# A change to a kernel

A Trainium2 kernel in raw Bass. Each change is traced through the code before it is run; then its result is given, and at the end why.

## The inputs

From the reference program:

~~~python
kernel_name = 'mk_gps_d2_gnn_r16_e8c618'
~~~

The reference program's inputs, by name, type and shape:

~~~text
x: float32 [3125, 256]
src: int32 [100000]
dst: int32 [100000]
edge_type_64: int32 [100000]
edge_weight: float32 [100000]
edge_weight_n2: float32 [100000]
L0_gnn_query_emb: float32 [256]
L0_gnn_Wq: float32 [256, 256]
L0_gnn_bq: float32 [256]
L0_gnn_Wk: float32 [256, 256]
L0_gnn_bk: float32 [256]
L0_gnn_Wv: float32 [256, 256]
L0_gnn_bv: float32 [256]
L0_gnn_rel_w: float32 [64, 64]
L0_gnn_Wo: float32 [256, 256]
L0_gnn_bo: float32 [256]
L0_gnn_gamma: float32 [256]
L0_gnn_beta: float32 [256]
L0_mix_Wq: float32 [4, 256, 256]
L0_mix_Wk: float32 [4, 256, 256]
L0_mix_Wv: float32 [4, 256, 256]
L0_mix_Wo: float32 [4, 256, 256]
L0_mix_bo: float32 [4, 256]
L0_mix_ln1_g: float32 [4, 256]
L0_mix_ln1_b: float32 [4, 256]
L0_mix_W1: float32 [4, 256, 1024]
L0_mix_b1: float32 [4, 1024]
L0_mix_W2: float32 [4, 1024, 256]
L0_mix_b2: float32 [4, 256]
L0_mix_ln2_g: float32 [4, 256]
L0_mix_ln2_b: float32 [4, 256]
L0_ffn_gate_w: float32 [256, 16]
L0_ffn_gate_b: float32 [16]
L0_ffn_w1: float32 [16, 256, 512]
L0_ffn_w2: float32 [16, 256, 512]
L0_ffn_w3: float32 [16, 512, 256]
L1_gnn_gamma: float32 [256]
L1_gnn_beta: float32 [256]
L1_gnn_W_in: float32 [256, 256]
L1_gnn_b_in: float32 [256]
L1_gnn_W_out: float32 [256, 256]
L1_gnn_b_out: float32 [256]
L1_gnn_W_x2i: float32 [512, 512]
L1_gnn_b_x2i: float32 [512]
L1_gnn_W_h2h: float32 [256, 512]
L1_mix_Wqkv: float32 [1536, 256]
L1_mix_Wout: float32 [256, 512]
L1_mix_bout: float32 [256]
L1_ffn_attention_mask: float32 [8, 1, 1, 256]
L1_ffn_wr: float32 [256, 1]
L1_ffn_br: float32 [1]
L1_ffn_w1: float32 [256, 1024]
L1_ffn_b1: float32 [1024]
L1_ffn_w2: float32 [1024, 256]
L1_ffn_b2: float32 [256]
~~~

## The kernel

This version passes the check below. Parts that the changes do not touch are left out, as marked.

~~~python
import struct
import concourse.bass as bass
from concourse import mybir
from contextlib import ExitStack
F32 = mybir.dt.float32
BF16 = mybir.dt.bfloat16
I32 = mybir.dt.int32
ALU = mybir.AluOpType
ACT = mybir.ActivationFunctionType
AX = mybir.AxisListType
ds = bass.ds
N = 3125
D = 256
P = 128
NT = -(-N // P)
TAIL = N - (NT - 1) * P
NU = 4
E = 100000
EP = 125
EC = E // EP
LAYERS = 4
# ... lines 22 to 28 stand in the diff
NP = NT * P
CELLS = NP * NP
# ... lines 31 to 33 left out
HEADS, HD, NREL = 4, 64, 64
NX, HX, TOP = 16, 512, 2
# ... lines 36 to 38 left out
def need(eng, sem, value):
    if not isinstance(value, int) or value > 0:
        eng.wait_ge(sem, value)
def steps(eng, count, unroll, lag, step, peel=1):
    for u in range(peel * unroll):
        step(u // unroll, u % unroll)
    with eng.Fori(peel, count // unroll) as i:
        for u in range(unroll):
            step(i, u)
    for u in range(count % unroll + lag):
        step(count // unroll, u)
def tile(i, u, k, unroll, count):
    t, r = i * unroll + (u - k), (u - k) % unroll
    return not isinstance(t, int) or 0 <= t < count, t, r
def uses(i, u, k, unroll, ring):
    v = u - k
    return (i + v // unroll) * (unroll // ring) + (v % unroll) // ring
def at(t):
    return ds(t, 1)
class LinAtt:
# ... lines 59 to 63 left out
        sb = lambda name, shape, dt=F32: k.sb(c, "l_" + name, shape, dt)
# ... lines 65 to 100 left out
    def on_dve(self, dve, T, q, u):
# ... lines 102 to 116 left out
        if (q, u) == (3, 0):
            dve.wait_ge(self.s_sq, T + 1)
            dve.tensor_reduce(va[:, :], self.SQ[:, :, :].rearrange("p j (h d) -> p (j h) d", h=LH), AX.X, ALU.add).then_inc(self.s_va, 1)
# ... lines 120 to 132 left out
    def on_act(self, act, T, q):
# ... lines 134 to 139 left out
        if q == 3:
            act.wait_ge(self.s_va, T + 1)
            act.activation(self.va[:, :], self.va[:, :], ACT.Sqrt, scale=1.0 / self.LD, bias=self.k.eps[:, :]).then_inc(self.s_sd, 1)
# ... lines 143 to 160 left out
    def finish_dve(self, dve):
        chunks = lambda x: x.rearrange("p (c n) -> p c n", c=2)
        dve.wait_ge(self.s_bd, 1)
        dve.tensor_tensor(self.CD[:, :, :], self.DOT[:, :].rearrange("p (c n) -> p c n", c=self.LC),
                          self.bd[:, :].unsqueeze(1).to_broadcast([P, self.LC, P]), ALU.mult).then_inc(self.s_cd, 1)
# ... lines 166 to 184 left out
        for ch in range(2):
# ... lines 186 to 188 left out
class Kernel:
# ... lines 190 to 193 left out
    def sb(self, ctx, name, shape, dt=F32):
        return ctx.enter_context(self.nc.sbuf_tensor(name, shape, dt))
# ... lines 196 to 265 left out
    def norm_x(self):
        nc, a, XN, RES = self.nc, self.a, self.XN, self.RES
        z_tail, s_in, s_st, s_sd, s_xn = (self.sem(f"x_{x}") for x in ("z", "in", "st", "sd", "xn"))
        with ExitStack() as c:
            X = self.sb(c, "x_X", [P, NT, D])
            st = self.sb(c, "x_stats", [P, NT, 6])
            mean, rstd = self.sb(c, "x_mean", [P, NT]), self.sb(c, "x_rstd", [P, NT])
            with nc.Block() as block:
                @block.sync
                def _(sp):
                    sp.wait_ge(z_tail, 1)
                    sp.dma_start(X[:, 0:NT - 1, :], a["x"][0:(NT - 1) * P, :].rearrange("(t p) d -> p t d", p=P)).then_inc(s_in, 16)
                    sp.dma_start(X[0:TAIL, NT - 1, :], a["x"][(NT - 1) * P:N, :]).then_inc(s_in, 16)
                @block.vector
                def _(dve):
                    dve.memset(X[:, NT - 1, :], 0.0).then_inc(z_tail, 1)
# ... lines 282 to 293 left out
                def _(act):
                    act.wait_ge(s_st, 1)
                    act.activation(rstd[:, :], rstd[:, :], ACT.Sqrt, bias=self.eps[:, :]).then_inc(s_sd, 1)
# ... lines 297 to 302 left out
    def sort_edges(self):
# ... lines 304 to 311 left out
        HC = 50
# ... lines 313 to 317 left out
        with ExitStack() as c:
# ... lines 319 to 321 left out
            CF, CROW = self.CELL, sb("crow", [P, 2, 4 * P])
# ... lines 323 to 340 left out
            with nc.Block() as block:
                @block.sync
                def _(sp):
                    for dst, x in ((DI, "dst"), (SI, "src"), (TI, "edge_type_64")):
                        sp.dma_start(dst[0:EP, 0:EC], a[x].rearrange("(p e) -> p e", p=EP)).then_inc(s_in, 16)
# ... lines 346 to 574 left out
    def place_pairs(self, pool, count):
        for _ in range(count):
            if self.placed < EC:
                i = self.placed
                need(pool, self.s_sc, 16 * i)
                pool.indirect_dma_start(self.pairs, bass.IndirectOffsetOnAxis(self.FARC[:, i:i + 1].bitcast(I32), 0),
                                        self.REC[:, i, 0:4].bitcast(F32), None, compute_op=ALU.add).then_inc(self.s_sc, 16)
                self.placed += 1
    def project(self):
# ... lines 584 to 589 left out
        with ExitStack() as c:
            W = self.sb(c, "p_W", [P, 2, 3 * D])
            bias = self.sb(c, "p_bias", [P, 3, D])
# ... lines 593 to 607 left out
                    def step(i, u):
                        on, t, r = tile(i, u, 1, NU, NT)
                        if on:
                            sp.wait_ge(s_kv, t + 1)
                            sp.dma_start(self.kv_tab[ds(t * P, P), :].rearrange("p (j d) -> p j d", j=2), kv[:, r % 2, :, :]).then_inc(s_out[r % 2], 16)
# ... lines 613 to 646 left out
                    def step(i, u):
                        on, t, r = tile(i, u, 0, NU, NT)
                        if on:
                            b = r % 2
                            act.wait_ge(s_tr, t + 1)
                            need(act, s_mm, t - 1)
                            act.activation(rowT[:, b, 0, :], pt[b][:, 0, :], ACT.Identity, bias=q01[:, 0:1])
                            act.activation(rowT[:, b, 1, :], pt[b][:, 1, :], ACT.Identity, bias=q01[:, 1:2]).then_inc(s_tt, 1)
# ... lines 655 to 679 left out
    def att_rows(self, keep):
# ... lines 681 to 689 left out
        with ExitStack() as c:
# ... lines 691 to 704 left out
            sums = [x[:, 0:HEADS * (HD + 1)] for x in pa]
# ... lines 706 to 711 left out
                    def step(i, u):
                        on, t, r = tile(i, u, 0, UB, RB)
                        if on and r % HB2 == 0:
                            h = r // HB2
                            need(sp, s_q, t - HB2)
                            sp.dma_start(dlb[:, h, :, :], self.dl_tab[ds(t * P, HB2 * P)].partition_broadcast(P)).then_inc(s_bc[h], 16)
                            sp.dma_start(tyb[:, h, :, :], self.ty_tab[ds(t * (ROW * P), HB2 * ROW * P)].partition_broadcast(NREL)).then_inc(s_bc[h], 16)
                        on, t, r = tile(i, u, 6, UB, RB)
                        if on:
                            sp.wait_ge(s_ev, t + 1)
                            sp.dma_start(self.row_tab[ds(t * P, P), :], arow[:, r, :]).then_inc(s_out[r], 16)
# ... lines 723 to 852 left out
    def att_nodes(self):
# ... lines 854 to 861 left out
        NR = SW // ROW
        with ExitStack() as c:
            sb = lambda name, shape, dt=F32: self.sb(c, "n_" + name, shape, dt)
            AR, oh = sb("AR", [P, 2, UB, HW]), sb("oh", [P, UB, P])
            MT, SCN = sb("MT", [P, HEADS, NR]), sb("SCN", [P, 2, HEADS, NR])
# ... lines 867 to 869 left out
            W = sb("W", [P, RB, HEADS])
# ... lines 871 to 875 left out
            with nc.Block() as block:
                @block.sync
                def _(sp):
                    def step(i, u):
                        on, t, r = tile(i, u, 0, 2 * UB, RB)
                        if on and r % UB == 0:
                            need(sp, s_pv, t - UB)
                            sp.dma_start(AR[:, r // UB, :, :], self.row_tab[ds(t * P, UB * P), :].rearrange("(t p) d -> p t d", p=P)).then_inc(s_ld[r // UB], 16)
                    steps(sp, RB, 2 * UB, 0, step)
                @block.gpsimd
                def _(pool):
                    self.place_pairs(pool, 15)
                    pool.wait_ge(s_w, 1)
                    def step(i, u):
                        on, t, r = tile(i, u, 0, 2 * UB, RB)
                        if on:
                            if r % UB == 0:
                                pool.wait_ge(s_ld[r // UB], i * 16 + 16)
                            x = AR[:, r // UB, r % UB, :].rearrange("p (h d) -> p h d", h=HEADS)
                            pool.tensor_tensor(x, x, W[:, at(t), :].squeeze(1).unsqueeze(2).to_broadcast([P, HEADS, HD + 1]), ALU.mult).then_inc(s_sc, 1)
# ... lines 896 to 898 left out
                def _(dve):
# ... lines 900 to 941 left out
                    dve.tensor_tensor(MT[:, :, :], SCN[:, 0, :, :], SCN[:, 1, :, :], ALU.max).then_inc(s_top, 1)
# ... lines 943 to 950 left out
                    def step(i, u):
# ... lines 952 to 954 left out
                        if on:
                            need(dve, s_pv, t - (UB - 1))
                            dve.tensor_scalar(oh[:, r % UB, :], self.iota_t[:, 0:P], self.DLC[:, at(t)], None, ALU.is_equal).then_inc(s_oh, 1)
# ... lines 958 to 996 left out
                    def step(i, u):
                        on, t, r = tile(i, u, 1, 2 * UB, RB)
                        if on:
                            pe.wait_ge(s_oh, t + 1)
                            pe.wait_ge(s_sc, t + 1)
                            need(pe, s_acc, t - 1)
                            pe.matmul(pv[r % 2], oh[:, r % UB, :], AR[:, r // UB, r % UB, :], start=True, stop=True).then_inc(s_pv, 1)
                    steps(pe, RB, 2 * UB, 1, step)
    def att_out(self):
# ... lines 1006 to 1011 left out
        with ExitStack() as c:
            sb = lambda name, shape, dt=F32: self.sb(c, "o_" + name, shape, dt)
            pb = lambda name, shape, dt=F32: self.pb(c, "o_" + name, shape, dt)
            X, VS = sb("X", [P, NT, D]), sb("VS", [P, NT, D])
# ... lines 1016 to 1022 left out
            with nc.Block() as block:
                @block.sync
                def _(sp):
                    sp.dma_start(W[:, :, :], a["L0_gnn_Wo"].rearrange("(c p) f -> p c f", p=P)).then_inc(s_in, 16)
                    for j, x in enumerate(("bo", "gamma", "beta")):
                        sp.dma_start(vec[:, j, :], a[f"L0_gnn_{x}"].partition_broadcast(P)).then_inc(s_in, 16)
                    sp.dma_start(VS[:, :, :], self.kv_tab[:, D:].rearrange("(t p) d -> p t d", p=P)).then_inc(s_in, 16)
                    sp.wait_ge(s_x, 1)
                    sp.dma_start(X[:, 0:NT - 1, :], a["x"][0:(NT - 1) * P, :].rearrange("(t p) d -> p t d", p=P)).then_inc(s_x, 16)
                    sp.dma_start(X[0:TAIL, NT - 1, :], a["x"][(NT - 1) * P:N, :]).then_inc(s_x, 16)
                @block.gpsimd
                def _(pool):
# ... lines 1035 to 1039 left out
                    with pool.Fori(0, NT) as t:
                        pool.tensor_tensor(RES[:, at(t), :], RES[:, at(t), :], X[:, at(t), :], ALU.add).then_inc(s_xr, 1)
                    self.place_pairs(pool, 22)
                @block.vector
                def _(dve):
                    dve.memset(X[:, NT - 1, :], 0.0).then_inc(s_x, 1)
# ... lines 1046 to 1084 left out
                def _(act):
                    def step(i, u):
                        on, t, r = tile(i, u, 0, NU, NT)
                        if on:
                            b = r % 2
                            act.wait_ge(s_tr, t + 1)
                            need(act, s_mm, t - 1)
                            act.activation(rowT[:, b, :, :], pt[b][:, :, :], ACT.Copy).then_inc(s_tt, 1)
                    steps(act, NT, NU, 0, step)
                    act.wait_ge(s_st, 1)
                    act.activation(rstd[:, :], rstd[:, :], ACT.Sqrt, bias=self.eps[:, :]).then_inc(s_sd, 1)
# ... lines 1096 to 1115 left out
    def mix0(self):
        nc, a, H = self.nc, self.a, self.RES
        MH, MD, FF, FC, GT = 8, 32, 1024, 8, 5
        SCALE = MD ** -0.25
        NG, GH = NT // GT, GT * P // 2
        n = self.sem
        names = ("w", "wf", "st", "sd", "row", "tr", "tt", "mm", "qk", "v", "cm", "cmt", "dg", "cmb", "kd", "ek", "cx", "cn", "ct", "ctt", "m", "ms",
                 "qd", "qe", "qr", "qtr", "qt", "y", "h", "st2", "sd2", "frow", "ftr", "ftt", "u", "gel", "fy", "fh",
                 "c0", "c1", "dE", "dP", "dV")
        S = {x: n("m_" + x) for x in names}
        s = lambda x: S[x]
        with ExitStack() as c:
# ... lines 1128 to 1130 left out
            g1, b1, g2, b2, bf = (sb(x, [P, k]) for x, k in (("g1", 2), ("b1", 2), ("g2", 2), ("b2", 2), ("bf", FC)))
# ... lines 1132 to 1134 left out
            QK = sb("QK", [P, NT, 2 * D])
# ... lines 1136 to 1142 left out
            flat = VX[:, :, :, :].rearrange("p t c n -> p (t c n)")
            W1 = flat[:, 0:2 * FF].rearrange("p (c f) -> p c f", c=2)
# ... lines 1145 to 1160 stand in the diff
                @block.gpsimd
                def _(pool):
# ... lines 1163 to 1171 left out
                        dve.bn_stats(st[:, at(t), :], H[:, at(t), :])
            for layer in range(LAYERS):
# ... lines 1174 to 1180 stand in the diff
                            self.place_pairs(pool, 1)
                    @block.sync
                    def _(sp):
                        w = lambda x: a["L0_mix_" + x]
                        for j, x in enumerate(("Wq", "Wk", "Wv")):
                            sp.dma_start(Wqkv[:, :, j * D:(j + 1) * D], w(x)[at(layer), :, :].squeeze(0).rearrange("(c p) f -> p c f", p=P)).then_inc(s("w"), 16)
                        for dst, x in ((g1, "ln1_g"), (b1, "ln1_b"), (g2, "ln2_g"), (b2, "ln2_b"), (bf, "b1")):
                            sp.dma_start(dst[:, :], w(x)[at(layer), :].squeeze(0).rearrange("(c p) -> p c", p=P)).then_inc(s("w"), 16)
# ... lines 1189 to 1201 stand in the diff
                        self.finish_stats(dve, st, mean[:, :], rstd[:, :], NT).then_inc(s("st"), 1)
                        dve.memset(CM[:, :], -BIG)
# ... lines 1204 to 1208 left out
                        def step(i, u):
                            on, t, r = tile(i, u, 0, NU, NT)
                            if on:
# ... lines 1212 to 1217 stand in the diff
                                dve.tensor_copy(VX[:, at(t), :, 0:P], pv[r % 2].rearrange("p (c n) -> p c n", c=2)).then_inc(s("v"), 1)
                                rows = slice(0, TAIL if isinstance(t, int) and t == NT - 1 else P)
# ... lines 1220 to 1225 stand in the diff
                        dve.drain()
# ... lines 1227 to 1230 left out
                        dve.tensor_copy(CMB[:, :], banks[2][:, 0:D])
                        dve.drain()
                        def step(i, u):
                            on, t, r = tile(i, u, 0, NU, NT)
                            if on:
                                need(dve, s("ek"), t - 1)
                                dve.tensor_tensor(KD[:, r % 2, :], QK[:, at(t), D:], CMB[:, :], ALU.subtract).then_inc(s("kd"), 1)
                                dve.tensor_tensor(H[:, at(t), :], H[:, at(t), :], brow[:, 0, :], ALU.add)
# ... lines 1239 to 1249 left out
                        dve.tensor_copy(M[:, :, :], banks[2][:, :].rearrange("p (c n) -> p c n", c=2)).then_inc(s("ms"), 1)
                        def step(i, u):
                            on, t, r = tile(i, u, 1, NU, NT)
                            if on:
                                b = r % 2
                                dve.wait_ge(s("qe"), t + 1)
                                dve.tensor_reduce(qs[:, b, :], mh(QE[:, b, :]), AX.X, ALU.add)
                            on0, t0, r0 = tile(i, u, 0, NU, NT)
                            if on0:
                                b0 = r0 % 2
                                need(dve, s("qe"), t0 - 1)
                                dve.tensor_reduce(qm[:, b0, :], mh(QK[:, at(t0), 0:D].squeeze(1)), AX.X, ALU.max)
# ... lines 1262 to 1264 left out
                            if on0:
                                dve.tensor_tensor(mh(QD[:, b0, :]), mh(QK[:, at(t0), 0:D].squeeze(1)), qm[:, b0, :].unsqueeze(2).to_broadcast([P, MH, MD]), ALU.subtract).then_inc(s("qd"), 1)
                            dve.drain()
                            if on:
                                dve.tensor_tensor(mh(QE[:, b, :]), mh(QE[:, b, :]), qs[:, b, :].unsqueeze(2).to_broadcast([P, MH, MD]), ALU.mult).then_inc(s("qr"), 1)
# ... lines 1270 to 1277 left out
                        self.finish_stats(dve, st, mean[:, :], rstd[:, :], NT).then_inc(s("st2"), 1)
# ... lines 1279 to 1295 stand in the diff
                                if on:
                                    for j in range(GT):
                                        t = g * GT + j
                                        if k == 0:
                                            need(dve, s("ftr"), t - 1 if j else t)
                                            dve.tensor_scalar(row[:, j % 2, :], H[:, at(t), :], mean[:, at(t)], rstd[:, at(t)],
                                                              ALU.subtract, ALU.mult).then_inc(s("frow"), 1)
# ... lines 1303 to 1318 stand in the diff
                        act.activation(rstd[:, :], rstd[:, :], ACT.Sqrt, bias=self.eps[:, :]).then_inc(s("sd"), 1)
                        act.wait_ge(s("w"), WALL)
                        def step(i, u):
                            on, t, r = tile(i, u, 0, NU, NT)
                            if on:
# ... lines 1324 to 1326 left out
                                for ch in range(2):
                                    last = act.activation(rowT[:, b, ch, :], pt[b][:, ch, :], ACT.Identity, scale=g1[:, ch:ch + 1], bias=b1[:, ch:ch + 1])
                                last.then_inc(s("tt"), 1)
                            on, t, r = tile(i, u, 1, NU, NT)
                            if on:
                                act.wait_ge(s("mm"), t + 1)
                                act.activation(QK[:, at(t), :], pqk[r % 2][:, :], ACT.Copy).then_inc(s("qk"), 1)
                        steps(act, NT, NU, 1, step)
                        def step(i, u):
                            on, t, r = tile(i, u, 0, NU, NT)
                            if on:
                                act.wait_ge(s("kd"), t + 1)
                                need(act, s("cx"), t - 1)
                                act.activation(EK[:, r % 2, :], KD[:, r % 2, :], ACT.Exp, scale=SCALE).then_inc(s("ek"), 1)
                        steps(act, NT, NU, 0, step)
                        def step(i, u):
                            on, t, r = tile(i, u, 0, NU, NT)
                            if on:
                                act.wait_ge(s("qd"), t + 1)
                                need(act, s("qtr"), t - 1)
                                act.activation(QE[:, r % 2, :], QD[:, r % 2, :], ACT.Exp, scale=SCALE).then_inc(s("qe"), 1)
                            on, t, r = tile(i, u, 2, NU, NT)
                            if on:
                                act.wait_ge(s("qtr"), t + 1)
                                need(act, s("y"), t - 1)
                                act.activation(rowT[:, r % 2, :, :], pt[r % 2], ACT.Copy).then_inc(s("qt"), 1)
                        steps(act, NT, NU, 2, step)
                        act.wait_ge(s("st2"), 1)
                        act.activation(rstd[:, :], rstd[:, :], ACT.Sqrt, bias=self.eps[:, :]).then_inc(s("sd2"), 1)
                        def step(i, u):
                            on, g, _ = tile(i, u, 0, 1, NG)
                            if on:
                                need(act, s("u"), g * (2 * FC))
                                for j in range(GT):
                                    t = g * GT + j
                                    act.wait_ge(s("ftr"), t + 1)
                                    for ch in range(2):
                                        last = act.activation(hT[:, ch, j * P:(j + 1) * P], pt[j % 2][:, ch, :], ACT.Identity, scale=g2[:, ch:ch + 1], bias=b2[:, ch:ch + 1])
                                    last.then_inc(s("ftt"), 1)
                                need(act, s("fy"), g * GT)
# ... lines 1367 to 1375 stand in the diff
                        def step(i, u):
                            on, t, r = tile(i, u, 0, NU, NT)
# ... lines 1378 to 1384 left out
                            if on:
# ... lines 1386 to 1389 left out
                                for ch in range(2):
                                    pe.matmul(pqk[b][:, :], rowT[:, b, ch, :], Wqkv[:, ch, 0:2 * D], start=ch == 0, stop=ch == 1)
# ... lines 1392 to 1400 stand in the diff
                        pe.matmul(banks[2][:, 0:D], self.ones[:, :], dg[:, :, :], start=True, stop=True).then_inc(s("cmb"), 1)
                        def step(i, u):
                            on, t, r = tile(i, u, 0, NU, NT)
                            if on:
                                pe.wait_ge(s("ek"), t + 1)
                                first, final = isinstance(t, int) and t == 0, isinstance(t, int) and t == NT - 1
                                rows = slice(0, TAIL if final else P)
                                for ch in range(2):
                                    last = pe.matmul(pcx[ch], EK[rows, r % 2, ch * P:(ch + 1) * P], VX[rows, at(t), ch, :], start=first, stop=final)
                                last.then_inc(s("cx"), 1)
# ... lines 1411 to 1416 left out
                        for ch in range(2):
                            last = pe.matmul(banks[2][:, ch * D:(ch + 1) * D], CT[:, ch, :], Wo[:, ch, :], start=True, stop=True)
# ... lines 1419 to 1440 left out
                        def step(i, u):
                            on, g, _ = tile(i, u, 0, 1, NG)
# ... lines 1443 to 1449 left out
                            on, g1_, _ = tile(i, u, 1, 1, NG)
                            if on:
                                pe.wait_ge(s("gel"), (g1_ + 1) * (2 * FC))
                                for j in range(GT):
                                    t = g1_ * GT + j
                                    need(pe, s("fh"), t - 1 if j else t)
# ... lines 1456 to 1478 stand in the diff
                        for x in names:
                            pool.sem_clear(S[x])
    def norm_rows(self, which):
        nc, XN, RES = self.nc, self.XN, self.RES
        s_st, s_sd = self.sem(which + "_st"), self.sem(which + "_sd")
        with ExitStack() as c:
            st = self.sb(c, which + "_stats", [P, NT, 6])
            mean, rstd = self.sb(c, which + "_mean", [P, NT]), self.sb(c, which + "_rstd", [P, NT])
            with nc.Block() as block:
# ... lines 1488 to 1499 left out
                def _(act):
                    act.wait_ge(s_st, 1)
                    act.activation(rstd[:, :], rstd[:, :], ACT.Sqrt, bias=self.eps[:, :]).then_inc(s_sd, 1)
    def route(self, ctx, xs_tab):
        nc, a, XN = self.nc, self.a, self.XN
        n = self.sem
        self.SLOT = SLOT = self.sb(ctx, "SLOT", [P, NT, 2], I32)
        self.GATE = GATE = self.sb(ctx, "GATE", [P, NT, 2])
        self.XTILE = XTILE = self.sb(ctx, "XTILE", [1, XT], I32)
# ... lines 1509 to 1511 left out
        with ExitStack() as c:
# ... lines 1513 to 1520 left out
            te, ti, tb = sb("te", [P, NX]), sb("ti", [P, NX], I32), sb("tb", [P, NX])
# ... lines 1522 to 1529 left out
            with nc.Block() as block:
                @block.sync
                def _(sp):
                    sp.dma_start(gw[:, :, :], a["L0_ffn_gate_w"].rearrange("(c p) f -> p c f", p=P)).then_inc(s_in, 16)
                    sp.dma_start(gb[:, :], a["L0_ffn_gate_b"].partition_broadcast(P)).then_inc(s_in, 16)
# ... lines 1535 to 1538 left out
                def _(dve):
# ... lines 1540 to 1542 left out
                    def step(i, u):
                        on, t, r = tile(i, u, 0, NU, NT)
                        if on:
                            need(dve, s_tr, t - 1)
                            dve.tensor_copy(row[:, r % 2, :], XN[:, at(t), :]).then_inc(s_row, 1)
                        on, t, r = tile(i, u, 2, NU, NT)
                        if on:
                            dve.wait_ge(s_mm, t + 1)
                            dve.tensor_tensor(LG[:, at(t), :], pl[r % 2][:, :], gb[:, :], ALU.add).then_inc(s_lg, 1)
# ... lines 1552 to 1603 left out
                    dve.tensor_tensor(TMP[:, :, :], TMP[:, :, :], tb[:, :].unsqueeze(1).to_broadcast([P, NT, NX]), ALU.add)
                    dve.drain()
                    for j, oh in enumerate((OH1, OH2)):
                        dve.tensor_tensor(FIRST[:, :, :], TMP[:, :, :], oh[:, :, :], ALU.mult)
                        dve.drain()
                        dve.tensor_reduce(sf[:, :], FIRST[:, :, :], AX.X, ALU.add)
# ... lines 1610 to 1615 left out
                    def step(i, u):
                        on, t, r = tile(i, u, 0, NU, NT)
                        if on:
                            act.wait_ge(s_tr, t + 1)
                            need(act, s_mm, t - 1)
                            act.activation(rowT[:, r % 2, :, :], pt[r % 2][:, :, :], ACT.Copy).then_inc(s_tt, 1)
# ... lines 1622 to 1625 left out
                def _(pe):
# ... lines 1627 to 1644 left out
                    pe.wait_ge(s_oh, 1)
                    pe.matmul(ppf[:, :, :], self.lower[:, :], OH[:, :, :], start=True, stop=True)
# ... lines 1647 to 1652 stand in the diff
                        on, t, r = tile(i, u, 0, NU, NT)
                        if on:
                            rows = TAIL if isinstance(t, int) and t == NT - 1 else P
                            need(pool, s_sc[r], i * 32)
                            pool.tensor_copy(srow[:, r, :], XN[:, at(t), :]).then_inc(s_cp, 1)
                            pool.tensor_copy(sidx[:, r, :], SLOT[:, at(t), :].squeeze(1)).then_inc(s_cp, 1)
                            pool.wait_ge(s_cp, t * 2 + 2)
                            for j in range(2):
# ... lines 1661 to 1666 stand in the diff
        nc, a, XTILE = self.nc, self.a, self.XTILE
        n = self.sem
        HC = HX // P
# ... lines 1670 to 1672 left out
        XU = 4
        with ExitStack() as c:
# ... lines 1675 to 1677 left out
            W1, W2, W3 = sb("W1", [P, XU, 2, HX]), sb("W2", [P, XU, 2, HX]), sb("W3", [P, XU, HC, D])
# ... lines 1679 to 1683 left out
            with nc.Block() as block:
                @block.sync
                def _(sp):
                    regs = [sp.alloc_register(f"e_x{j}") for j in range(XU)]
                    ex = [None]
                    def step(i, u):
                        if u % XU == 0 and (not isinstance(i, int) or i < XT // XU):
                            sp.load(regs, XTILE[0:1, ds(i * XU, XU)])
                            ex[0] = [sp.snap(g, min_val=0, max_val=NX - 1) for g in regs]
                        on, t, r = tile(i, u, 0, XU, XT)
                        if on:
                            e = ex[0][r]
                            need(sp, s_tr, t - 3)
                            sp.dma_start(XS[:, r, :], xs_tab[ds(t * P, P), :]).then_inc(s_x[r], 16)
                            need(sp, s_h, t - 3)
                            sp.dma_start(W1[:, r, :, :], a["L0_ffn_w1"][at(e), :, :].squeeze(0).rearrange("(c p) f -> p c f", p=P)).then_inc(s_w[r], 16)
                            sp.dma_start(W2[:, r, :, :], a["L0_ffn_w2"][at(e), :, :].squeeze(0).rearrange("(c p) f -> p c f", p=P)).then_inc(s_w[r], 16)
                            need(sp, s_y, t - 3)
                            sp.dma_start(W3[:, r, :, :], a["L0_ffn_w3"][at(e), :, :].squeeze(0).rearrange("(c p) f -> p c f", p=P)).then_inc(s_w3[r], 16)
                    steps(sp, XT, XU, 0, step)
                @block.gpsimd
                def _(pool):
                    self.place_pairs(pool, 100)
# ... lines 1707 to 1723 left out
                def _(act):
                    def step(i, u):
# ... lines 1726 to 1741 left out
                        if on:
                            act.wait_ge(s_ys, t + 1)
                            act.dma_start(ys_tab[ds(t * P, P), :], ys[:, r % 2, :]).then_inc(s_out[r % 2], 16)
# ... lines 1745 to 1783 left out
    def combine(self, ys_tab):
# ... lines 1785 to 1788 left out
        with ExitStack() as c:
            Y, idx = self.sb(c, "c_Y", [P, 4, 2, D]), self.sb(c, "c_idx", [P, 4, 2], I32)
            with nc.Block() as block:
                @block.gpsimd
                def _(pool):
                    def step(i, u):
                        on, t, r = tile(i, u, 0, NU, NT)
                        if on:
                            need(pool, s_used, t - 3)
                            need(pool, s_got[r], i * 32)
                            pool.tensor_copy(idx[:, r, :], SLOT[:, at(t), :].squeeze(1)).then_inc(s_cp, 1)
                            pool.wait_ge(s_cp, t + 1)
                            for j in range(2):
                                pool.sem_inc(s_turn, 1)
                                pool.indirect_dma_start(Y[:, r, j, :], None, ys_tab, bass.IndirectOffsetOnAxis(idx[:, r, j:j + 1], 0)).then_inc(s_got[r], 16)
# ... lines 1804 to 1806 left out
                    def step(i, u):
                        on, t, r = tile(i, u, 0, NU, NT)
                        if on:
                            dve.wait_ge(s_got[r], i * 32 + 32)
                            for j in range(2):
                                last = dve.scalar_tensor_tensor(out=RES[:, at(t), :], in0=Y[:, r, j, :], scalar=GATE[:, at(t), j], in1=RES[:, at(t), :], op0=ALU.mult, op1=ALU.add)
                                if j:
                                    last.then_inc(s_used, 1)
                                dve.drain()
                    steps(dve, NT, NU, 0, step)
    def batch_norm(self, HB, FIO):
# ... lines 1818 to 1822 left out
        with ExitStack() as c:
            sb = lambda name, shape, dt=F32: self.sb(c, "b_" + name, shape, dt)
            pb = lambda name, shape, dt=F32: self.pb(c, "b_" + name, shape, dt)
            W, vec, bias = sb("W", [P, 2, 2 * D]), sb("vec", [P, 2, D]), sb("bias", [P, 2, D])
# ... lines 1827 to 1831 left out
            with nc.Block() as block:
                @block.sync
                def _(sp):
                    for j, x in enumerate(("in", "out")):
                        sp.dma_start(W[:, :, j * D:(j + 1) * D], a[f"L1_gnn_W_{x}"].rearrange("(c p) f -> p c f", p=P)).then_inc(s_in, 16)
                        sp.dma_start(bias[:, j, :], a[f"L1_gnn_b_{x}"].partition_broadcast(P)).then_inc(s_in, 16)
                    for j, x in enumerate(("gamma", "beta")):
                        sp.dma_start(vec[:, j, :], a[f"L1_gnn_{x}"].partition_broadcast(P)).then_inc(s_in, 16)
# ... lines 1840 to 1846 left out
                def _(dve):
# ... lines 1848 to 1851 left out
                    def step(i, u):
                        on, t, r = tile(i, u, 0, NU, NT)
                        if on:
                            need(dve, s_sq, t - 1)
                            dve.tensor_tensor(HB[:, at(t), :], XN[:, at(t), :], mean[:, :], ALU.subtract)
                            dve.drain()
                            dve.tensor_tensor(sq[:, r % 2, :], HB[:, at(t), :], HB[:, at(t), :], ALU.mult).then_inc(s_mean, 1)
# ... lines 1859 to 1864 left out
                    def step(i, u):
# ... lines 1866 to 1874 left out
                        if on:
                            b = r % 2
                            dve.wait_ge(s_mm, t + 1)
                            dve.tensor_tensor(FIO[:, at(t), :, :].squeeze(1), pf[b][:, :].rearrange("p (j d) -> p j d", j=2), bias[:, :, :], ALU.add).then_inc(s_f, 1)
# ... lines 1879 to 1881 left out
                def _(act):
                    act.wait_ge(s_var, 1)
                    act.activation(var[:, :], pvar[:, :], ACT.Sqrt, scale=1.0 / N, bias=self.eps[:, :]).then_inc(s_sd, 1)
                    def step(i, u):
                        on, t, r = tile(i, u, 0, NU, NT)
                        if on:
                            act.wait_ge(s_tr, t + 1)
                            need(act, s_mm, t - 1)
                            act.activation(rowT[:, r % 2, :, :], pt[r % 2][:, :, :], ACT.Copy).then_inc(s_tt, 1)
# ... lines 1891 to 1900 left out
                    def step(i, u):
                        on, t, r = tile(i, u, 0, NU, NT)
                        if on:
                            first, final = isinstance(t, int) and t == 0, isinstance(t, int) and t == NT - 1
                            rows = slice(0, TAIL if final else P)
                            pe.wait_ge(s_mean, t + 1)
                            last = pe.matmul(pvar[:, :], self.ones[rows, :], sq[rows, r % 2, :], start=first, stop=final)
                            last.then_inc(s_sq, 1)
                            if final:
                                pe.wait_ge(s_sq, NT)
                                pe.sem_inc(s_var, 1)
# ... lines 1912 to 1930 left out
    def pair_sums(self, HB, FIO, AIN):
# ... lines 1932 to 1935 left out
        NG = -(-NT // 2)
        with ExitStack() as c:
# ... lines 1938 to 1948 left out
            with nc.Block() as block:
                @block.sync
                def _(sp):
                    L.load(sp)
                    sp.dma_start(self.hb_tab.rearrange("(t p) d -> p t d", p=P), HB[:, :, :]).then_inc(s_park, 16)
                    for t in range(NT):
                        if t == 1:
                            sp.wait_ge(s_park, 16)
                        if t > 1:
                            sp.wait_ge(s_in, NG * (t - 1))
                            sp.wait_ge(s_tr, NG * (t - 1))
                        sp.dma_start(strips[t % 2], self.pairs[t * P * NP:(t + 1) * P * NP, :].rearrange("(p d) c -> p (d c)", p=P)).then_inc(s_x[t % 2], 16)
                    sp.wait_ge(s_in, NG * (NT - 1))
                    sp.wait_ge(s_tr, NG * (NT - 1))
# ... lines 1963 to 1967 left out
                def _(dve):
# ... lines 1969 to 1971 left out
                    def strip(t, j, b):
                        for v in range(32):
                            if v % 2 and v < NT or v == NT - 1:
                                g = v // 2
                                k = 2 if v % 2 else 1
                                dve.wait_ge(s_in, t * NG + (g + 1))
# ... lines 1978 to 1999 left out
                def _(pe):
                    L.ready(pe)
                    def strip(t, j, b):
                        X = strips[b].rearrange("p (d c) -> p d c", c=2)
# ... lines 2004 to 2124 left out
    def last_ffn(self, w_tab, out):
        nc, a, XN, RES = self.nc, self.a, self.XN, self.RES
        FF, FC, GT = 1024, 8, 5
        NG, GH = NT // GT, GT * P // 2
# ... lines 2129 to 2132 left out
        with ExitStack() as c:
            sb = lambda name, shape, dt=F32: self.sb(c, "f_" + name, shape, dt)
            pb = lambda name, shape, dt=F32: self.pb(c, "f_" + name, shape, dt)
            W1, W2, bf, brow = sb("W1", [P, 2, FF]), sb("W2", [P, FC, D]), sb("bf", [P, FC]), sb("brow", [1, D])
            row, hT, G1 = sb("rows", [P, 2, D]), sb("hT", [P, 2, GT * P]), sb("G1", [P, FC, GT * P])
# ... lines 2138 to 2141 left out
            G, GA, GK, gm, g1 = sb("G", [P, NT]), sb("GA", [P, NT]), sb("GK", [P, NT]), sb("gm", [P, 1]), sb("g1", [1, 1])
            gs, cand, pre, cum, left = sb("gs", [P, 1]), sb("cand", [P, NT]), sb("pre", [P, NT]), sb("cum", [P, NT]), sb("left", [P, 1])
            pt = [pb(f"pt{b}", [P, 2, P]) for b in range(2)]
            pu = [pb(f"pu{b}", [P, GH]) for b in range(4)]
# ... lines 2146 to 2290 left out
        self.pairs, self.cell_tab = self.dram("pairs", [CELLS + E, 2]), self.dram("cell_tab", [EC, EP])
# ... lines 2292 to 2297 left out
        self.REC, self.FARC = self.sb(table, "REC", [EP, EC, 8], BF16), self.sb(table, "FARC", [EP, EC])
# ... lines 2299 to 2304 left out
                self.CELL, self.FARF, self.C2 = self.sb(cells, "CELL", [EP, EC]), self.sb(cells, "FARF", [EP, EC]), self.sb(cells, "C2", [EP, 1])
# ... lines 2306 to 2350 left out
~~~

## The check

Each version is built for the chip and then run in the instruction-level simulator with its race detector on. The run must end, and the outputs must be finite and agree with the reference within bounds. A version can fail by a data race, a semaphore race, a deadlock, NaN or inf, wrong values, a read of memory that it has not written, or a refusal by the build. The simulator fills memory that was never written with NaN and refuses most reads of bytes that still belong to an earlier tile.

## Change 1, to the kernel above

~~~diff
--- before.py
+++ after.py
@@ -22,7 +22,7 @@
 SW = 1024
 ROW = 4
 UB = 4
-BESIDE = (40, 90, 90, 90)
+BESIDE = 95
 RB = 240
 SR = RB // 2
 MT = 8
@@ -1145,16 +1145,13 @@
             W2 = flat[:, 2 * FF:2 * FF + FC * D].rearrange("p (c f) -> p c f", c=FC)
             G = QK[:, 0:10, :].rearrange("p t c -> p (t c)").rearrange("p (f n) -> p f n", f=FC)
             hT = QK[:, 10:15, :].rearrange("p t c -> p (t c)")[:, 0:2 * GT * P].rearrange("p (c n) -> p c n", c=2)
-            crow = QK[0:EP, 15:19, :].rearrange("p t c -> p (t c)")[:, 0:2 * MT * EP].rearrange("p (b e n) -> p b e n", b=2, e=MT)
-            same = QK[0:EP, 19:21, :].rearrange("p t c -> p (t c)").bitcast(BF16)[:, 0:2 * MT * EP].rearrange("p (b e n) -> p b e n", b=2, e=MT)
-            place = sb("place", [EP, MT])
+            crow, same, place = sb("crow", [EP, 2, MT, EP]), sb("same", [EP, 2, MT, EP], BF16), sb("place", [EP, 2, MT])
             banks = [pb(f"bank{b}", [P, 512]) for b in range(8)]
             pt = [banks[b][:, 0:D].rearrange("p (c n) -> p c n", c=2) for b in range(2)]
             pqk, pv = [banks[2], banks[3]], [banks[4][:, 0:D], banks[5][:, 0:D]]
             pcx = [banks[6][:, 0:P + 1], banks[7][:, 0:P + 1]]
-            pu = [banks[b] for b in (2, 3, 6)]
-            met = banks[7][0:EP, 0:8 * MT].rearrange("p (e j) -> p e j", j=8)
-            edges = lambda t: slice((layer * NT + t) * MT, (layer * NT + t + 1) * MT)
+            met = [banks[b][0:EP, 0:8 * MT].rearrange("p (e j) -> p e j", j=8) for b in (6, 7)]
+            edges = lambda layer, t: ds((layer * NT + t) * MT, MT)
             py = [banks[4][:, 0:D], banks[5][:, 0:D]]
             mh = lambda x: x.rearrange("p (h d) -> p h d", h=MH)
             with nc.Block() as block:
@@ -1174,7 +1171,7 @@
                 with nc.Block() as block:
                     @block.gpsimd
                     def _(pool):
-                        for _ in range(BESIDE[layer]):
+                        for _ in range(BESIDE):
                             t = self.placed // MT - layer * NT
                             if t >= 0 and self.placed % MT == 0:
                                 pool.wait_ge(s("dV"), t + 1)
@@ -1189,13 +1186,15 @@
                         sp.dma_start(brow[:, 0, :], w("bo")[at(layer), :].squeeze(0).partition_broadcast(P)).then_inc(s("w"), 16)
                         sp.dma_start(brow[:, 1, :], w("b2")[at(layer), :].squeeze(0).partition_broadcast(P)).then_inc(s("w"), 16)
                         sp.dma_start(Wo[:, :, :], w("Wo")[at(layer), :, :].squeeze(0).rearrange("(c p) f -> p c f", p=P)).then_inc(s("w"), 16)
+                        def step(i, u):
+                            on, t, r = tile(i, u, 0, NU, NT)
+                            if on:
+                                need(sp, s("dE"), t - 1)
+                                sp.dma_start(crow[:, r % 2, :, :], self.cell_tab[edges(layer, t), :].partition_broadcast(EP)).then_inc(s(f"c{r % 2}"), 16)
+                        steps(sp, NT, NU, 0, step)
                         sp.wait_ge(s("cx"), NT)
                         sp.dma_start(W1, w("W1")[at(layer), :, :].squeeze(0).rearrange("(c p) f -> p c f", p=P)).then_inc(s("wf"), 16)
                         sp.dma_start(W2, w("W2")[at(layer), :, :].squeeze(0).rearrange("(c p) f -> p c f", p=P)).then_inc(s("wf"), 16)
-                        sp.wait_ge(s("h"), NT)
-                        for t in range(NT):
-                            need(sp, s("dE"), t - 1)
-                            sp.dma_start(crow[:, t % 2, :, :], self.cell_tab[edges(t), :].partition_broadcast(EP)).then_inc(s(f"c{t % 2}"), 16)
                     WALL = 16 * 11
                     @block.vector
                     def _(dve):
@@ -1212,6 +1211,9 @@
                                 need(dve, s("tr"), t - 1)
                                 dve.tensor_scalar(row[:, r % 2, :], H[:, at(t), :], mean[:, at(t)], rstd[:, at(t)],
                                                   ALU.subtract, ALU.mult).then_inc(s("row"), 1)
+                                dve.wait_ge(s(f"c{r % 2}"), 16 * uses(i, u, 0, NU, 2) + 16)
+                                need(dve, s("dP"), t - 1)
+                                dve.tensor_tensor(same[:, r % 2, :, :], crow[:, r % 2, :, :], self.CELL[:, edges(layer, t)].unsqueeze(2).to_broadcast([EP, MT, EP]), ALU.is_equal).then_inc(s("dE"), 1)
                             on, t, r = tile(i, u, 2, NU, NT)
                             if on:
                                 dve.wait_ge(s("mm"), t + 1)
@@ -1220,6 +1222,12 @@
                                 need(dve, s("cm"), t)
                                 dve.wait_ge(s("qk"), t + 1)
                                 dve.tensor_tensor(CM[rows, :], CM[rows, :], QK[rows, at(t), D:], ALU.max).then_inc(s("cm"), 1)
+                                found, sums = met[r % 2], self.REC[:, edges(layer, t), 0:4].bitcast(F32)
+                                dve.wait_ge(s("dP"), t + 1)
+                                dve.tensor_reduce(sums, found[:, :, 0:6].rearrange("p e (w j) -> p e w j", j=3), AX.X, ALU.add)
+                                dve.scalar_tensor_tensor(out=place[:, r % 2, :], in0=found[:, :, 6], scalar=self.C2[:, :], in1=self.FARC[:, edges(layer, t)], op0=ALU.is_lt, op1=ALU.mult)
+                                dve.drain()
+                                dve.tensor_tensor(self.FARC[:, edges(layer, t)].bitcast(I32), place[:, r % 2, :], self.FARF[:, edges(layer, t)], ALU.add).then_inc(s("dV"), 1)
                         steps(dve, NT, NU, 2, step)
                         dve.wait_ge(s("cmt"), 1)
                         dve.tensor_reduce(cmT[:, :], pt[0], AX.X, ALU.max)
@@ -1279,17 +1287,6 @@
                         dve.wait_ge(s("sd2"), 1)
                         dve.reciprocal(rstd[:, :], rstd[:, :])
                         dve.drain()
-                        def same_pairs(t):
-                            dve.wait_ge(s(f"c{t % 2}"), 16 * (t // 2 + 1))
-                            need(dve, s("dP"), t - 1)
-                            dve.tensor_tensor(same[:, t % 2, :, :], crow[:, t % 2, :, :], self.CELL[:, edges(t)].unsqueeze(2).to_broadcast([EP, MT, EP]), ALU.is_equal).then_inc(s("dE"), 1)
-                        def merge(t):
-                            dve.wait_ge(s("dP"), t + 1)
-                            sums = self.REC[:, edges(t), 0:4].bitcast(F32)
-                            dve.tensor_reduce(sums, met[:, :, 0:6].rearrange("p e (w j) -> p e w j", j=3), AX.X, ALU.add)
-                            dve.scalar_tensor_tensor(out=place[:, :], in0=met[:, :, 6], scalar=self.C2[:, :], in1=self.FARC[:, edges(t)], op0=ALU.is_lt, op1=ALU.mult)
-                            dve.drain()
-                            dve.tensor_tensor(self.FARC[:, edges(t)].bitcast(I32), place[:, :], self.FARF[:, edges(t)], ALU.add).then_inc(s("dV"), 1)
                         def step(i, u):
                             for k in (0, 1):
                                 on, g, _ = tile(i, u, k, 1, NG)
@@ -1303,16 +1300,11 @@
                                             dve.drain()
                                             dve.tensor_tensor(H[:, at(t), :], H[:, at(t), :], brow[:, 1, :], ALU.add)
                                         else:
-                                            if t:
-                                                merge(t - 1)
-                                            same_pairs(t)
                                             dve.wait_ge(s("fy"), t + 1)
                                             dve.tensor_tensor(H[:, at(t), :], H[:, at(t), :], py[j % 2], ALU.add).then_inc(s("fh"), 1)
                                             dve.drain()
                                             dve.bn_stats(st[:, at(t), :], H[:, at(t), :])
-                        for g in range(NG + 1):
-                            step(g, 0)
-                        merge(NT - 1)
+                        steps(dve, NG, 1, 1, step)
                     @block.scalar
                     def _(act):
                         act.wait_ge(s("st"), 1)
@@ -1367,9 +1359,8 @@
                                 for f in range(FC):
                                     for h in range(2):
                                         act.wait_ge(s("u"), g * (2 * FC) + (2 * f + h + 1))
-                                        act.activation(G[:, f, h * GH:(h + 1) * GH], pu[(2 * f + h) % 3][:, 0:GH], ACT.Gelu, bias=bf[:, f:f + 1]).then_inc(s("gel"), 1)
-                        for g in range(NG):
-                            step(g, 0)
+                                        act.activation(G[:, f, h * GH:(h + 1) * GH], banks[(2, 3, 6, 7)[2 * (f % 2) + h]][:, 0:GH], ACT.Gelu, bias=bf[:, f:f + 1]).then_inc(s("gel"), 1)
+                        steps(act, NG, 1, 0, step)
                     @block.tensor
                     def _(pe):
                         pe.wait_ge(s("w"), WALL)
@@ -1392,9 +1383,15 @@
                                 for ch in range(2):
                                     last = pe.matmul(pv[b], rowT[:, b, ch, :], Wqkv[:, ch, 2 * D:], start=ch == 0, stop=ch == 1)
                                 last.then_inc(s("mm"), 1)
+                                pe.wait_ge(s("dE"), t + 1)
+                                need(pe, s("dV"), t - 1)
+                                for e in range(MT):
+                                    last = pe.matmul(met[b][:, e, 0:7], same[:, b, e, :], self.REC[:, ds((layer * NT + t) * MT + e, 1), 0:7].squeeze(1), start=True, stop=True)
+                                last.then_inc(s("dP"), 1)
                         steps(pe, NT, NU, 1, step)
                         pe.wait_ge(s("cm"), NT)
                         pe.wait_ge(s("qk"), NT)
+                        pe.wait_ge(s("dV"), NT)
                         pe.transpose(pt[0][:, 0, :], CM[:, 0:P], self.identf[:, :])
                         pe.transpose(pt[0][:, 1, :], CM[:, P:], self.identf[:, :]).then_inc(s("cmt"), 1)
                         pe.wait_ge(s("dg"), 1)
@@ -1456,23 +1453,17 @@
                                     for f in range(FC):
                                         last = pe.matmul(py[j % 2], G[:, f, j * P:(j + 1) * P], W2[:, f, :], start=f == 0, stop=f == FC - 1)
                                     last.then_inc(s("fy"), 1)
-                                    pe.wait_ge(s("dE"), t + 1)
-                                    need(pe, s("dV"), t)
-                                    for e in range(MT):
-                                        last = pe.matmul(met[:, e, 0:7], same[:, t % 2, e, :], self.REC[:, (layer * NT + t) * MT + e, 0:7], start=True, stop=True)
-                                    last.then_inc(s("dP"), 1)
                             on, g, _ = tile(i, u, 0, 1, NG)
                             if on:
                                 pe.wait_ge(s("ftt"), (g + 1) * GT)
                                 for f in range(FC):
                                     for h in range(2):
-                                        need(pe, s("gel"), g * (2 * FC) + (2 * f + h - 2))
+                                        need(pe, s("gel"), g * (2 * FC) + (2 * f + h - 3))
                                         for ch in range(2):
-                                            last = pe.matmul(pu[(2 * f + h) % 3][:, 0:GH], W1[:, ch, f * P:(f + 1) * P], hT[:, ch, h * GH:(h + 1) * GH],
+                                            last = pe.matmul(banks[(2, 3, 6, 7)[2 * (f % 2) + h]][:, 0:GH], W1[:, ch, f * P:(f + 1) * P], hT[:, ch, h * GH:(h + 1) * GH],
                                                              start=ch == 0, stop=ch == 1)
                                         last.then_inc(s("u"), 1)
-                        for g in range(NG + 1):
-                            step(g, 0)
+                        steps(pe, NG, 1, 1, step)
                 with nc.Block() as block:
                     @block.gpsimd
                     def _(pool):
@@ -1647,6 +1638,7 @@
                     pe.matmul(ptot[:, :, :], self.ones[:, :], OH[:, :, :], start=True, stop=True).then_inc(s_pf, 1)
                 @block.gpsimd
                 def _(pool):
+                    self.place_pairs(pool, 18)
                     pool.wait_ge(s_slot, 1)
                     pool.wait_ge(s_z, 1 + 16 * (XT // 8))
                     def step(i, u):
@@ -1661,6 +1653,7 @@
                                 pool.sem_inc(s_turn, 1)
                                 pool.indirect_dma_start(xs_tab, bass.IndirectOffsetOnAxis(sidx[0:rows, r, j:j + 1], 0), srow[0:rows, r, :], None).then_inc(s_sc[r], 16)
                     steps(pool, NT, NU, 0, step)
+                    self.place_pairs(pool, 2)
                     for r in range(NU):
                         pool.wait_ge(s_sc[r], 32 * ((NT + NU - 1 - r) // NU))
     def experts(self, xs_tab, ys_tab):
~~~

### Trace

1. Hunks in order.
   - `BESIDE`: 40/90/90/90 becomes 95 per layer.
   - `crow`, `same`, `place`: the first two leave their `QK` aliases, and `place` gains two slots.
   - `met`: banks 6 and 7 instead of bank 7. `edges` becomes a `ds`.
   - sync: the `crow` loads move ahead of W1/W2, inside `steps`.
   - vector: the compare and the merge move into the first row loop, and the FFN loop becomes `steps`.
   - scalar and tensor: the `u` ring grows from three banks to four.
   - tensor: the `met` matmuls move to the QKV loop, with a new wait on `dV`.
   - `route`: `place_pairs` of 18 and 2.

2. Do the edges cover the record? `(layer * NT + t) * MT` runs to (3·25+24)·8 = 792, plus 8 gives 800 = `EC`. `cell_tab` is `[EC, EP]`, so a load brings [8,125] to each of 125 partitions and fills `crow[:, b]` exactly. In bounds.

3. Loop coverage. `steps(sp, NT, NU, 0)` gives i=0 with u 0..3, i=1..5, then i=6, u=0, which is t=24. Slot `r % 2` equals t % 2 because NU is 4. DVE, with lag 2, reaches i=6, u=2: the merge tile is 24 and the front tile is out of range. At i=1, u=0 the merge has t=2, r=2, slot 0, which is right.

4. `crow` reuse. The load of t needs `dE` ≥ t-1, so the compare of t-2 is complete: at t=2 the wait is 1, at t=13 it is 12, at t=24 it is 23. DVE waits `16 * uses(i, u, 0, NU, 2) + 16`. For t=0 that is 16; for t=13 (i=3, u=1) uses is 6, giving 112, the seventh load on c1; for t=24 it is 12, giving 208, the thirteenth on c0. Could two DMAs share a semaphore in flight? The next load on c0 waits for the compare that followed the full count, so no. The Trainium skill's DMA page warns of exactly that sharing, and here the semaphores are one per slot.

5. `same` and `met`. The compare of t needs `dP` ≥ t-1, so PE has finished t-2 in that slot. PE waits `dE` ≥ t+1 and `dV` ≥ t-1, so the merge of t-2 has left bank 6 or 7. Could PE write a bank that DVE reads? While DVE reads tile t-1 in one bank, PE writes t in the other. The `dV` increment sits on the last `tensor_tensor`, behind `dve.drain()`, so both PSUM reads are over. The PSUM page of the Trainium skill names same-bank, same-quadrant access by two engines as an error, and these waits prevent it. The eight `start=True` matmuls use disjoint columns and accumulate nothing, so clearing the bank's bits loses no sum.

6. Record bytes. PE reads `REC[..., 0:7]` for its own tile, and DVE writes columns 0:4 of that tile after `dP` ≥ t+1. Other tiles are separate bytes. `place` is written, drained, then read; the `FARC` read by `scalar_tensor_tensor` is also ahead of the drain before `FARC` is overwritten. Each new DVE operation has at most one PSUM input.

7. Does the interleaving lock? Number the steps n. At step n PE handles transpose n and then tile n-1, asking `dV` ≥ n-2, the merge of n-3, made in DVE step n-1. DVE step n-1 asks `dP` ≥ n-2 both for its compare and for its merge; that is PE step n-2. It also asks `mm` ≥ n-2, again PE step n-2, and `tr` ≥ n-2, PE step n-3. PE's `dE` ≥ n is met by the front half of DVE step n-1. Each of these dependencies points to an earlier step. First trips: DVE steps 0 and 1 compare tiles 0 and 1 with no PE requirement from `dP`; PE step 1 does tile 0; DVE step 2 merges it. Tail: PE step 25 does tile 24 with `dE` 25 and `dV` 23; DVE step 26 merges it. No cycle. SP's W1 load waits for `cx`, after its `crow` loop, whose final need is `dE` 23, earlier than any `cx`.

8. Banks 6 and 7 then become `pcx`. `pe.wait_ge(s("dV"), NT)` precedes the first context matmul, so the last merge reads are closed. In the FFN, sequence m=2f+h uses bank index m % 4 on both PE and ACT. PE waits `gel` ≥ 16g+m-3, the activation of m-4, which used the same bank. At g=0, m=4 the wait is 1; at g=2, m=0 it is 29, and 28 was index 0. Right, since 16 is divisible by 4. The remaining FFN use of banks 4 and 5 is unchanged. Bank 7 is new to this ring, but PE passes the context normalisation before it; the lines of that handover are left out, and bank 6 takes the same route.

9. The FFN `steps(..., NG, 1, 1)` has NG=5: step 0, i=1..4, then step 5 from the tail. `tile(i,0,1,1,5)` gives g=i-1, covering 0..4 across i=1..5. At i=1 the dynamic wait on `fh` is 0 for j=0 and for j=1, met at once. ACT with lag 0 covers 0..4. Pool now waits for `dV` earlier in the block, with no other engine waiting on it.

10. Placement order. Layer 0 places edges 0..94; at placed=88, t=11 waits `dV` ≥ 12. Each i inside a group is covered by its group wait. Layer 1 starts at 95, so t=95//8-25=-14, and its last, 189, was merged in layer 0. Layers 2 and 3 end at 284 and 379, both well behind the merges. In `route`, the 20 further edges were merged long before, and `self.s_sc` is separate from the local ring `s_sc[r]`. `need(pool, self.s_sc, 16 * i)` serialises accumulating DMAs, as the DMA page requires.

11. Is `pairs` zeroed, and `cell_tab` written, before these earlier uses? The printed layer block had no wait for either before this change, so the ordering lies in left-out lines ahead of the block. Nothing printed shows a late write. The semaphores are cleared by pool in a later block; c0 and c1 have had their final counts waited on by DVE.

12. Space and dynamic operands. New bytes per partition: `crow` 8000, `same` 4000, `place` 64. The total cannot be formed since allocations are left out. Named large ones are `QK` 51200, `VX` about 25800, `RES` and `XN` 25600 each, `REC` 12800, the three edge arrays 9600; these reach about 150600, leaving room under 208 KiB. PSUM remains eight banks. Dynamic `REC` columns start at multiples of 16 bytes, so the F32 bitcast is aligned.

13. Forecast: no fault stands. The riskiest new access is `met[b]` sharing banks 6 and 7 with `pcx`, closed by `pe.wait_ge(s("dV"), NT)`; the residual doubts are the unseen space total and the build's handling of dynamic bitcasts. The version should pass.

Verdict before the run: it passes the check (chance of passing: 82 in 100).

### Result

The version passed the check. It also gave the right result on a Trainium2 chip.

## Why change 1 passed

A near version failed with a data race:

~~~text
RaceCondition: Single-core race (core 0)
WRITE(m_place) without proper synchronization with prior op READ(m_place) which is DVE instruction #545, but this WRITE is only synchronized with DVE instructions through #544.
Prior Instruction I-2625 : DVE TensorTensor out=[dt.int32@FARC_set:[[800, 125], [1, 8]]] in=[dt.float32@m_place_set:[[8, 125], [1, 8]], dt.float32@FARF_set:[[800, 125], [1, 8]]] op=AluOpType.add  update:S[m_dV]++1
[cut]
~~~

From that version to this one:

~~~diff
--- before.py
+++ after.py
@@ -1146,5 +1146,5 @@
             G = QK[:, 0:10, :].rearrange("p t c -> p (t c)").rearrange("p (f n) -> p f n", f=FC)
             hT = QK[:, 10:15, :].rearrange("p t c -> p (t c)")[:, 0:2 * GT * P].rearrange("p (c n) -> p c n", c=2)
-            crow, same, place = sb("crow", [EP, 2, MT, EP]), sb("same", [EP, 2, MT, EP], BF16), sb("place", [EP, MT])
+            crow, same, place = sb("crow", [EP, 2, MT, EP]), sb("same", [EP, 2, MT, EP], BF16), sb("place", [EP, 2, MT])
             banks = [pb(f"bank{b}", [P, 512]) for b in range(8)]
             pt = [banks[b][:, 0:D].rearrange("p (c n) -> p c n", c=2) for b in range(2)]
@@ -1226,7 +1226,7 @@
                                 dve.wait_ge(s("dP"), t + 1)
                                 dve.tensor_reduce(sums, found[:, :, 0:6].rearrange("p e (w j) -> p e w j", j=3), AX.X, ALU.add)
-                                dve.scalar_tensor_tensor(out=place[:, :], in0=found[:, :, 6], scalar=self.C2[:, :], in1=self.FARC[:, edges(layer, t)], op0=ALU.is_lt, op1=ALU.mult)
+                                dve.scalar_tensor_tensor(out=place[:, r % 2, :], in0=found[:, :, 6], scalar=self.C2[:, :], in1=self.FARC[:, edges(layer, t)], op0=ALU.is_lt, op1=ALU.mult)
                                 dve.drain()
-                                dve.tensor_tensor(self.FARC[:, edges(layer, t)].bitcast(I32), place[:, :], self.FARF[:, edges(layer, t)], ALU.add).then_inc(s("dV"), 1)
+                                dve.tensor_tensor(self.FARC[:, edges(layer, t)].bitcast(I32), place[:, r % 2, :], self.FARF[:, edges(layer, t)], ALU.add).then_inc(s("dV"), 1)
                         steps(dve, NT, NU, 2, step)
                         dve.wait_ge(s("cmt"), 1)
@@ -1639,4 +1639,5 @@
                 @block.gpsimd
                 def _(pool):
+                    self.place_pairs(pool, 18)
                     pool.wait_ge(s_slot, 1)
                     pool.wait_ge(s_z, 1 + 16 * (XT // 8))
@@ -1653,4 +1654,5 @@
                                 pool.indirect_dma_start(xs_tab, bass.IndirectOffsetOnAxis(sidx[0:rows, r, j:j + 1], 0), srow[0:rows, r, :], None).then_inc(s_sc[r], 16)
                     steps(pool, NT, NU, 0, step)
+                    self.place_pairs(pool, 2)
                     for r in range(NU):
                         pool.wait_ge(s_sc[r], 32 * ((NT + NU - 1 - r) // NU))
~~~

The easiest place to break is `place`. Merge t writes it with `scalar_tensor_tensor`; the preceding merge's last `tensor_tensor` may still be reading it. The near version used one slot; its other difference, the two `place_pairs` calls in `route`, does not touch `place`. Its message names that pair: a WRITE of `m_place` against the READ by DVE #545, the `TensorTensor` that increments `m_dV`, with ordering only through #544.

The waits show why. Merge t waits `dP` ≥ t+1. Before that increment PE waited only `need(pe, s("dV"), t - 1)`, which covers merges through t-2. At t=13 this means `dV` ≥ 12, so merge 11 is finished but merge 12 is not covered. With `place[:, r % 2, :]`, merge 13 writes slot 1, last read by merge 11, which the semaphore chain covers. The `dve.drain()` inside merge 12 also follows merge 11's read.

The kernel before the change had one `place` too, but PE then waited `need(pe, s("dV"), t)`, so `dP` for t implied that merge t-1 had finished. With that wait relaxed by one tile and, in the new loop, no `dve.drain()` between one merge's last `tensor_tensor` and the next merge's write, one slot is no longer enough; the second slot restores the margin. The deciding rule comes from the message: a DVE write needs an explicit ordering after an earlier DVE instruction's read of the same bytes. The other rings, `crow` and `same` (which had two slots before) and the new `met` ring, have two slots with waits on the use two tiles back.

The trace in hindsight. The forecast was right, but the protection of `place` was not tested. Step 6 says it "is written, drained, then read", which is true inside one merge and leaves out the next merge's write over that read. Steps 4, 5 and 7 recount correctly and close `crow`, `same`, `met` and the interleaving. One number is false: step 12 lists "New bytes per partition" with "`place` 64"; the old `place` had 32, so 32 are new. Step 10's starting count for `placed` and step 11's early ordering rest on left-out lines. The pass settles the doubts about the space total and the build's acceptance of dynamic bitcasts.

To carry over. When a cross-engine wait is relaxed from the previous tile to the one before it, check every scratch buffer in that chain, also those that one engine alone writes and reads, for a write that can follow the previous tile's unfinished read.
